# A change to a kernel

A Trainium2 kernel in raw Bass. Each change is traced through the code before it is run; then its result is given, and at the end why.

## The kernel

This version passes the check below. Parts that the changes do not touch are left out, as marked.

~~~python
import concourse.bass as bass
from concourse import mybir
from contextlib import ExitStack
import math
def xattn_moe_kernel(nc, x, ctx, mask, w_q, b_q, w_k, b_k, w_v, b_v, w_o, b_o,
                     w_p, sim, temp, w1, b1, w2, b2, out):
    f32, bf16, i32, u32 = mybir.dt.float32, mybir.dt.bfloat16, mybir.dt.int32, mybir.dt.uint32
    ALU, ACT, AX = mybir.AluOpType, mybir.ActivationFunctionType, mybir.AxisListType
    NB, S, D = x.shape
    SK = ctx.shape[1]
    NE, _, F = w1.shape
    H = 16
# ... lines 13 to 15 left out
    NTOK = NB * S
    NP = NB // 2
    TOPK = 2
# ... lines 19 to 28 left out
    PART = NB * 3 // 4
    N_TILES = (NTOK * TOPK + NE * (P - 1)) // P
    FULL_TILES = -(-(PART * S * TOPK - NE * (P - 1)) // P)
    PART_DONE = (PART * S * TOPK + NE * (P - 1)) // P
    PART_TILES = [FULL_TILES, N_TILES - FULL_TILES]
    ROW = 132
    SKIP = 1 << 20
    RING = 2
    FRING = 8
    N_CONSTS = 16
    N_ZEROS = 3
    AHEAD = 3
    DRAINED = 20
# ... lines 42 to 47 stand in the diff
    assert (NE - 1) * FC < 32
    lists = nc.dram_tensor("lists", (NE * REGION, ROW), f32, kind="Internal").ap()
    results = nc.dram_tensor("results", (TOPK * NTOK, D), f32, kind="Internal").ap()
    est = ExitStack()
    with est:
        def sb(name, shape, dt=f32):
            return est.enter_context(nc.sbuf_tensor(name, shape, dt))
        def sem(name):
            return est.enter_context(nc.semaphore(name))
        identf = sb("identf", [P, P])
        identb = sb("identb", [P, P], bf16)
# ... lines 59 to 66 left out
        dests = sb("dests", [P, NB, TOPK], i32)
# ... lines 68 to 122 left out
        x2 = sb("x2", [P, NB, D])
        rows = sb("rows", [P, RING, 2, TOPK, ROW])
# ... lines 125 to 130 left out
        diff = sb("diff", [P, NB])
        ohs = sb("ohs", [P, 2, TOPK, NE])
# ... lines 133 to 135 left out
        prod = sb("prod", [P, 2 * TOPK, NE])
        slots = sb("slots", [P, RING, 2 * TOPK], i32)
# ... lines 138 to 158 left out
        didx = sb("didx", [P, FRING], i32)
# ... lines 160 to 163 left out
        expd = sb("expd", [P, NB])
        den = sb("den", [P, NB])
        p1 = sb("p1", [P, NB])
        p2 = sb("p2", [P, NB])
        xt = sb("xt", [P, FRING, ROW])
        w1c = sb("w1c", [P, 2, F])
        xtT = sb("xtT", [P, 2, P])
        h = sb("h", [P, 2, F])
        hT = sb("hT", [P, 2, F])
        eo = sb("eo", [P, FRING, D])
        CH = 4
# ... lines 175 to 181 stand in the diff
        ps_t = est.enter_context(nc.psum_tensor("ps_t", [P, 2, 512], f32))
        ps_x = est.enter_context(nc.psum_tensor("ps_x", [P, 512], f32))
        ps_o = est.enter_context(nc.psum_tensor("ps_o", [P, 512], f32))
        tabs = [[bank[:, 512 - (n + 1) * PTT:512 - n * PTT] for n in range(3)] for bank in (ps_s[:, 0, :], ps_o)]
        assert HG * SK <= 512 - 3 * PTT
        l_w, l_sim, l_bqk, l_mask, l_rows, l_ffn = (
            sem(n) for n in ("l_w", "l_sim", "l_bqk", "l_mask", "l_rows", "l_ffn"))
        consts, filled, prefilled = sem("consts"), sem("filled"), sem("prefilled")
        wt_done, wt_copied, wpt_copied, simt_copied = (sem(n) for n in ("wt_done", "wt_copied", "wpt_copied", "simt_copied"))
        sim_sqd, sim_inv, sim_dir, simt_done, wgp_done, wgp_copied = (
            sem(n) for n in ("sim_sqd", "sim_inv", "sim_dir", "simt_done", "wgp_done", "wgp_copied"))
        mask_step, mask_ready, bvo_done, bo_ready = sem("mask_step"), sem("mask_ready"), sem("bvo_done"), sem("bo_ready")
        zeroed, itemp, headmask4_ready, bqs_ready = (sem(n) for n in ("zeroed", "itemp", "headmask4_ready", "bqs_ready"))
        x_loaded = [sem(f"x_loaded{r}") for r in range(RING)]
        c_loaded = [sem(f"c_loaded{r}") for r in range(RING)]
        scattered = [sem(f"scattered{r}") for r in range(RING)]
        names = ("bn1 ln1 bn2 ln2 var1 var2 n2_ready rs1 rs2 rn_ready xn_ready xb_ready xT_done xT_ready q_done q_ready cT_done cT_ready k_done k_ready "
                 "kbd_ready v_done v_ready s_done maxA max23 subA sub2 expA exp2 exp3 t0_done t1_done t2_done t3_done "
                 "t0_ready t1_ready t2_ready t3_ready sums_ready rec_ready recx_ready recT_done recT_ready av_done cx_ready "
                 "o_done x2_ready xn2_ready dest_ready xn2T_done xn2T_ready g_done sq_ready dots_ready "
                 "gv_ready top_ready idx_ready diff_ready ohs_ready sel_ready selmid_ready selsum_ready "
                 "rank_done rk_ready prod_ready slot_ready").split()
        E = {n: sem(n) for n in names}
# ... lines 205 to 222 stand in the diff
            assert known(b) or b.min_val >= 0
            if known(b):
                b = min(b, n - 1)
            if not known(b) or b >= 0:
                eng.wait_ge(s, b + 1)
        def after_b(eng, s, b):
            after(eng, s, b, NB)
        def after_tile(eng, s, j):
            after(eng, s, j, N_TILES)
        def settled(eng):
            eng.nop(nofuse=True)
        def after_dma(eng, ring, b, r, n=16):
            assert known(b) or b.min_val >= r
            if not known(b) or b >= 0:
                eng.wait_ge(ring[r], (b - r) * (n // len(ring)) + n)
        def steps(eng, step, first, last, lo, hi, body=RING, between=None):
            n = (hi - lo + 1) // body * body
            for i in range(first, lo + 1):
                if between is not None:
                    between(i)
                if i < lo:
                    step(i, i)
            with eng.Fori(lo, lo + n - body + 1, body) as i0:
                for u in range(body):
                    step(i0 + u, lo + u)
            for i in range(lo + n, last + 1):
                step(i, i)
        def has(i, k, n=NP):
            return not known(i) or 0 <= i + k < n
# ... lines 252 to 255 left out
        def _(sp):
            def step(J, m):
                r = m % RING
                if has(J, 0):
                    after(sp, E["xn_ready"], J - RING)
                    after(sp, E["xb_ready"], J - RING)
                    sp.dma_start(xin[:, r, :, :], (x[2 * J:2 * J + 2, :, :] if known(J) else x[bass.ds(J * 2, 2), :, :]
                                                   ).rearrange("a s d -> s a d")).then_inc(x_loaded[r], 16)
                    after(sp, E["cT_done"], J - RING)
                    sp.dma_start(cin[0:SK, r, :, :], (ctx[2 * J:2 * J + 2, :, :] if known(J) else ctx[bass.ds(J * 2, 2), :, :]
                                                      ).rearrange("a s d -> s a d")).then_inc(c_loaded[r], 16)
            step(0, 0)
            sp.dma_start(wnat[:, 1, :], w_k).then_inc(l_w, 16)
            sp.dma_start(wnat[:, 0, :], w_q).then_inc(l_w, 16)
            sp.dma_start(simn[:, :], sim).then_inc(l_sim, 16)
            sp.dma_start(b1n[:, :], b1.rearrange("e (c f) -> (e c) f", f=P)).then_inc(l_sim, 16)
            sp.dma_start(maski[:, :], mask.rearrange("a b q k -> (a b q) k")).then_inc(l_mask, 16)
            step(1, 1)
            sp.dma_start(w1s[:, :].rearrange("p (e f) -> p e f", e=NE), w1.rearrange("e d f -> d e f")).then_inc(l_ffn, 16)
            sp.dma_start(w2s[:, :].rearrange("p (e c d) -> p e c d", e=NE, c=FC),
                          w2.rearrange("e (c p) d -> p e c d", p=P)).then_inc(l_ffn, 16)
            sp.dma_start(b2s[:, :], b2.rearrange("e d -> (e d)").partition_broadcast(P)).then_inc(l_ffn, 16)
            steps(sp, step, RING, NP - 1, RING, NP - 1)
            sp.wait_ge(filled, 1)
            for e in range(NE):
                sp.dma_start(lists[e * REGION:e * REGION + P, :], fill[:, :]).then_inc(prefilled, 16)
            def rows_are_there(part, batches):
                for r in range(RING):
                    sp.wait_ge(scattered[r], batches // (2 * RING) * 16 * 2 * TOPK)
                sp.wait_ge(rows_ready, part + 1)
            sp.wait_ge(prefilled, 16 * NE)
# ... lines 287 to 294 stand in the diff
            early = PART_TILES[0] // FRING * FRING
            steps(sp, load_tile, 0, early - 1, FRING, early - 1, FRING)
            rows_are_there(1, NB)
            res = results.rearrange("(k c t p) d -> c k p t d", k=TOPK, t=CH, p=P)
            def all_returned(tiles):
                for r in range(FRING):
# ... lines 301 to 307 stand in the diff
            for j in range(late, max(N_TILES, late + PART // CH)):
                if j < N_TILES:
                    load_tile(j, j)
                if j < late + PART // CH:
                    load_results(j - late)
# ... lines 313 to 323 stand in the diff
            nc.gpsimd.memset(identf[:, :], 0.0).then_inc(consts, 1)
            nc.gpsimd.memset(onesb[:, :], 1.0).then_inc(consts, 1)
            nc.gpsimd.memset(headmask[:, :], 1.0).then_inc(consts, 1)
            nc.gpsimd.memset(neghalf[:, :], -0.5).then_inc(consts, 1)
            nc.gpsimd.memset(fill[:, :], 0.0).then_inc(consts, 1)
            nc.gpsimd.memset(selsum[:, 0, 0, :], 0.0).then_inc(consts, 1)
            pool.wait_ge(consts, 6)
            nc.gpsimd.affine_select(out=identf[:, :], in_=identf[:, :], compare_op=ALU.not_equal, fill=1.0, base=0,
                                    pattern=[[-1, P]], channel_multiplier=1).then_inc(consts, 1)
            nc.gpsimd.affine_select(out=headmask[:, :], in_=headmask[:, :], compare_op=ALU.is_ge, fill=0.0, base=0,
                                    pattern=[[-DH, H]], channel_multiplier=1).then_inc(consts, 1)
# ... lines 335 to 342 left out
            nc.gpsimd.iota(starts[:, 2, :, :], [[0, 2], [F, NE]], base=0, channel_multiplier=0,
                           allow_small_or_imprecise_dtypes=True).then_inc(consts, 1)
            nc.gpsimd.iota(list_base[:, :, :], [[0, 2], [REGION, NE]], base=P, channel_multiplier=0,
                           allow_small_or_imprecise_dtypes=True).then_inc(consts, 1)
            nc.gpsimd.iota(iota_p[:, :], [[1, 1]], base=0, channel_multiplier=1,
                           allow_small_or_imprecise_dtypes=True).then_inc(consts, 1)
            nc.gpsimd.iota(dests[:, :, :], [[P, NB], [NTOK, TOPK]], base=0, channel_multiplier=1).then_inc(consts, 1)
            nc.gpsimd.iota(fill[:, D:D + 1].bitcast(i32), [[1, 1]], base=SKIP, channel_multiplier=0).then_inc(filled, 1)
            pool.wait_ge(consts, N_CONSTS)
            pool.dma_start(bo_row[:, :], b_o.partition_broadcast(P)).then_inc(l_rows, 16)
# ... lines 353 to 365 stand in the diff
                r = m % RING
                after_dma(pool, scattered, J - RING, r, 16 * 2 * TOPK)
                settled(pool)
                nc.gpsimd.tensor_copy(rows[:, r, :, :, D:D + 1].rearrange("p s k o -> p (s k o)").bitcast(i32), pair(dests, J)
                                      ).then_inc(E["dest_ready"], 1)
            def similarity():
                pool.wait_ge(sim_sqd, 1)
                nc.gpsimd.tensor_scalar(sim_n2[:, 1:2], sim_n2[:, 0:1], NORM_EPS2, 1.0, ALU.max, ALU.mult).then_inc(sim_inv, 1)
                pool.wait_ge(sim_inv, 1)
                nc.gpsimd.tensor_tensor(sim_n2[:, 2:3], sim_n2[:, 1:2], neghalf[0:NE, :], ALU.pow).then_inc(sim_inv, 1)
                pool.wait_ge(sim_inv, 2)
                pool.wait_ge(itemp, 1)
                nc.gpsimd.tensor_tensor(sim_n2[:, 3:4], sim_n2[:, 2:3], invtemp[0:NE, :], ALU.mult).then_inc(sim_inv, 1)
            def first_power(J, m):
# ... lines 380 to 383 left out
                nc.gpsimd.tensor_scalar(ve1[:, :], mv1[:, r, :, 1], LN_EPS, 1.0, ALU.add, ALU.mult).then_inc(E["var1"], 1)
# ... lines 385 to 387 left out
            def second_power(J, m):
# ... lines 389 to 392 left out
                nc.gpsimd.tensor_scalar(ve2[:, :], mv2[:, r, :, 1], LN_EPS, 1.0, ALU.add, ALU.mult).then_inc(E["var2"], 1)
# ... lines 394 to 396 left out
            def gate_power(J, m):
# ... lines 398 to 401 left out
                nc.gpsimd.tensor_scalar(n2c[:, :], n2[:, r, :], NORM_EPS2, 1.0, ALU.max, ALU.mult).then_inc(E["n2_ready"], 1)
# ... lines 403 to 405 left out
            def first_norm(J, m):
# ... lines 407 to 410 left out
                for s in range(2):
                    last = nc.gpsimd.tensor_scalar(xn[:, s, :], xin[:, r, s, :], mv1[:, r, s, 0:1], rstd1[:, r, s:s + 1],
                                                   ALU.subtract, ALU.mult)
                last.then_inc(E["xn_ready"], 1)
            def residual_start(J, m):
                r = m % 2
                after_dma(pool, x_loaded, J, r)
                nc.gpsimd.tensor_tensor(pair(x2, J).rearrange("p (a n) -> p a n", a=2), xin[:, r, :, :],
                                        bo[:, :].unsqueeze(1).to_broadcast([P, 2, D]), ALU.add).then_inc(E["xb_ready"], 1)
            def keys_by_head(J, m):
                after(pool, E["k_ready"], J)
                after_b(pool, E["s_done"], J * 2 - 3)
                nc.gpsimd.tensor_tensor(kbd[:, m % 2, :, :, :], kT[:, :, :].unsqueeze(2).to_broadcast([P, 2, HG, SK]),
                                        headmask4[:, :].unsqueeze(1).unsqueeze(3).to_broadcast([P, 2, HG, SK]), ALU.mult
                                        ).then_inc(E["kbd_ready"], 1)
            def step(J, m):
# ... lines 427 to 439 left out
                if has(J, -2, NP - 2):
                    scatter(J - 2, m - 2, 1)
                if has(J, -1, NP - 1):
                    gate_power(J - 1, m - 1)
                if has(J, -2, NP - 2):
                    scatter(J - 2, m - 2, 0)
                if has(J, -1, NP - 2):
                    destinations(J - 1, m - 1)
                if has(J, 0):
                    second_power(J, m)
# ... lines 450 to 461 stand in the diff
                nc.gpsimd.indirect_dma_start(results, bass.IndirectOffsetOnAxis(ap=didx[:, r:r + 1], axis=0),
                                             eo[:, r, :], None, bounds_check=TOPK * NTOK - 1, oob_is_err=False
                                             ).then_inc(returned[r], 16)
# ... lines 465 to 484 stand in the diff
                for b in mine:
                    nc.gpsimd.tensor_tensor(x2[:, b, :], ys[:, c, 0, b % CH, :], x2[:, b, :], ALU.add).then_inc(pool_sum1, 1)
                for b in mine:
                    pool.wait_ge(pool_sum1, summed_before(b + 1, True))
                    nc.gpsimd.tensor_tensor(x2[:, b, :], ys[:, c, 1, b % CH, :], x2[:, b, :], ALU.add).then_inc(pool_sum2, 1)
        @block.tensor
        def _(pe):
            pe.wait_ge(l_w, 16 * 5)
            pe.wait_ge(consts, N_CONSTS)
            for n in range(4):
# ... lines 495 to 513 left out
            def scores(J, m, s):
# ... lines 515 to 518 left out
                for g in range(G):
                    rws = slice(g * QR, (g + 1) * QR)
# ... lines 521 to 578 left out
            def turn_context(J, m):
                r = m % 2
                after_dma(pe, c_loaded, J, r)
# ... lines 582 to 607 left out
            def step(J, m):
# ... lines 609 to 621 left out
                if known(J - 1) and J - 1 == PART // 2 + 3:
                    after_b(pe, E["subA"], 2 * (J - 1) - 1)
                    count_rows(PART // 2 - 1, ps_s[:, 0, 512 - NE:512])
# ... lines 625 to 651 left out
                if known(J - 2) and J - 2 == NP - 1:
                    after_b(pe, E["subA"], NB - 1)
# ... lines 654 to 746 left out
            steps(pe, step, 1, 17, 6, 14)
# ... lines 748 to 750 left out
            def tile(j, m):
                if has(j, 2, N_TILES):
                    r, q = m % 2, (m + 2) % FRING
                    after_dma(pe, xt_loaded, j + 2, q)
                    after_tile(pe, FE["xtT_ready"], j)
                    nc.tensor.transpose(ps_u[r][:, 0:P], xt[:, q, 0:D], identf[:, :]).then_inc(FE["xtT_done"], 1)
                if has(j, 1, N_TILES):
                    r = (m + 1) % 2
                    after_tile(pe, FE["xtT_ready"], j + 1)
                    after_tile(pe, FE["w1c_ready"], j + 1)
                    after_tile(pe, FE["h_ready"], j - 1)
# ... lines 762 to 764 left out
                    last.then_inc(FE["up_done"], 1)
                if has(j, -1, N_TILES):
# ... lines 767 to 770 left out
                    after_tile(pe, FE["act_ready"], j - 1)
                    after_tile(pe, FE["eo_ready"], b - 2)
# ... lines 773 to 775 left out
                    last.then_inc(FE["down_done"], 1)
            def between(j):
# ... lines 778 to 787 left out
                elif j == DRAINED - 1:
                    after(pe, E["rk_ready"], NP - 1)
                    count_rows(NP - 1, ps_x[:, 0:NE])
                elif j == DRAINED + 8:
                    after(pe, E["xn2T_ready"], NP - 1)
                    tables(1)
                elif j == DRAINED + 11:
                    pe.wait_ge(tab_ready, 5)
            steps(pe, tile, -2, N_TILES, DRAINED + 11, N_TILES - 3, FRING, between)
        @block.scalar
        def _(act):
# ... lines 799 to 804 left out
            nc.scalar.activation(warm[:, :], neghalf[:, :], ACT.Exp)
# ... lines 806 to 831 left out
            def exp_first(J, s):
                p = pr[:, s, 0:HA, :].rearrange("p h k -> p (h k)")
                after_b(act, E["subA"], J * 2 + s)
                nc.scalar.activation(p, p, ACT.Exp).then_inc(E["expA"], 1)
            def exp_second(J, s):
                p = pr[:, s, HA:HB, :].rearrange("p h k -> p (h k)")
                after_b(act, E["sub2"], J * 2 + s)
                nc.scalar.activation(p, p, ACT.Exp).then_inc(E["exp2"], 1)
            def exp_last(J, m, s):
# ... lines 841 to 846 left out
                for hd in range(HB, H):
                    last = nc.scalar.activation(pr[:, s, hd, :], ps_s[:, 3, (hd - HB) * SK:(hd - HB + 1) * SK], ACT.Exp,
# ... lines 849 to 928 left out
                if has(J, -2, NP - 1):
                    turned(J - 2)
                if has(J, -1):
                    probs_out(J - 1, 1, 2)
                if has(J, -1):
                    sums_out(J - 1)
            act.wait_ge(zeroed, N_ZEROS)
            act.wait_ge(bqs_ready, 1)
            step(-1, -1)
            act.wait_ge(wt_done, 2)
# ... lines 939 to 944 stand in the diff
                r = m % 2
                if has(j, 2, N_TILES):
                    b = j + 2
                    e = act.value_load(tab_w[0:1, b:b + 1] if known(b) else tab_w[0:1, bass.ds(b, 1)],
                                       min_val=0, max_val=(NE - 1) * F)
                    after_tile(act, FE["up_done"], j)
                    settled(act)
                    nc.scalar.activation(w1c[:, r, :], w1s[:, bass.ds(e, F)], ACT.Copy).then_inc(FE["w1c_ready"], 1)
                if has(j, 0, N_TILES):
                    after_tile(act, FE["h_ready"], j)
                    after_tile(act, FE["down_done"], j - 2)
                    nc.scalar.activation(hT[:, r, :], h[:, r, :], ACT.Gelu).then_inc(FE["act_ready"], 1)
            def between(j):
                if j == 4:
                    turned(NP - 1)
                elif j == 8:
                    gated(NP - 1, NP - 1)
                elif j == DRAINED + 11:
# ... lines 963 to 977 stand in the diff
            nc.vector.memset(ones16[:, :], 1.0).then_inc(zeroed, 1)
            nc.vector.memset(rows[:, :, :, :, :], 0.0).then_inc(zeroed, 1)
            dve.wait_ge(zeroed, N_ZEROS)
            dve.wait_ge(consts, N_CONSTS)
            nc.vector.tensor_reduce(headmask4[:, :], headmask[:, :].rearrange("p (g j) -> p j g", g=G), AX.X, ALU.add
                                    ).then_inc(headmask4_ready, 1)
            dve.wait_ge(l_bqk, 16 * 3)
            nc.vector.tensor_scalar(bqs[:, :], bq[:, :], SCALE, None, ALU.mult).then_inc(bqs_ready, 1)
            def bank(n, nb=1):
                return ps_s[:, n:n + nb, 0:HG * SK].rearrange("p n (h k) -> p n h k", k=SK)
# ... lines 988 to 994 left out
            def less_maximum(J, s, n):
# ... lines 996 to 1000 left out
                hd = slice(n * HG, (n + nb) * HG)
                nc.vector.tensor_tensor(pr[:, s, hd, :].rearrange("p (n h) k -> p n h k", h=HG), bank(n, nb),
                                        grouped(mx[:, s, hd]).unsqueeze(3).to_broadcast([P, nb, HG, SK]),
                                        ALU.add).then_inc(E["subA" if n == 0 else "sub2"], 1)
            def sum_most(J, m, s):
                after_b(dve, E["exp2"], J * 2 + s)
                nc.vector.tensor_reduce(sums[:, m % 2, s, 0:HB], pr[:, s, 0:HB, :], AX.X, ALU.add).then_inc(E["sums_ready"], 1)
            def reciprocals(J, m):
                after_b(dve, E["sums_ready"], J * 2 + 1)
                after_b(dve, E["exp3"], J * 2 + 1)
                nc.vector.reciprocal(rec[:, :], sums[:, m % 2, :, :].rearrange("p s h -> p (s h)")).then_inc(E["rec_ready"], 1)
# ... lines 1012 to 1016 left out
            def context(J):
# ... lines 1018 to 1020 left out
                nc.vector.tensor_tensor(cxT[:, :], ps_o[:, 0:256], recT[:, :], ALU.mult).then_inc(E["cx_ready"], 1)
            def residual(J):
                after(dve, E["o_done"], J)
                after(dve, E["xb_ready"], J)
                nc.vector.tensor_tensor(pair(x2, J), ps_o[:, 256:512], pair(x2, J), ALU.add).then_inc(E["x2_ready"], 1)
            def at(ap, b):
                return ap[:, b, :] if known(b) else ap[:, bass.ds(b, 1), :].rearrange("p a n -> p (a n)")
            def second_stats(J):
# ... lines 1029 to 1031 left out
                for s in range(2):
                    last = nc.vector.bn_stats(st2[:, s, :], at(x2, J * 2 + s))
# ... lines 1034 to 1041 left out
            def first_stats(J, m):
                after_dma(dve, x_loaded, J, m % RING)
# ... lines 1044 to 1055 left out
            def second_norm(J, m):
# ... lines 1057 to 1059 left out
                after_dma(dve, scattered, J - RING, m % RING, 16 * 2 * TOPK)
                for s in range(2):
                    last = nc.vector.tensor_scalar(rows[:, m % RING, s, :, 0:D], at(x2, J * 2 + s).unsqueeze(1).to_broadcast([P, TOPK, D]),
                                                   mv2[:, r, s, 0:1], rstd2[:, r, s:s + 1], ALU.subtract, ALU.mult)
                last.then_inc(E["xn2_ready"], 1)
            def gates(J, m):
# ... lines 1066 to 1068 left out
                for s in range(2):
                    last = nc.vector.tensor_scalar(gv[:, s, :], dots[:, s, :], rn[:, r, s:s + 1], MASKED, ALU.mult, ALU.max)
# ... lines 1071 to 1077 left out
            def best_places(J):
# ... lines 1079 to 1083 left out
                dcol = diff[:, 2 * J:2 * J + 2] if known(J) else diff[:, bass.ds(J * 2, 2)]
                nc.vector.tensor_tensor(dcol, top8[:, :, 1], top8[:, :, 0], ALU.subtract).then_inc(E["diff_ready"], 1)
            def one_hots(J):
                after(dve, E["idx_ready"], J)
                nc.vector.tensor_tensor(ohs[:, :, :, :], iota_e[:, 0:NE].unsqueeze(1).unsqueeze(1).to_broadcast([P, 2, TOPK, NE]),
                                        idx8[:, :, 0:TOPK].unsqueeze(3).to_broadcast([P, 2, TOPK, NE]), ALU.is_equal
                                        ).then_inc(E["ohs_ready"], 1)
            def chosen(J):
                after(dve, E["ohs_ready"], J)
                after(dve, E["rank_done"], J - 1)
                nc.vector.tensor_tensor(sel[:, :, :], ohs[:, :, 0, :], ohs[:, :, 1, :], ALU.add).then_inc(E["sel_ready"], 1)
            def chosen_sum(J, m):
# ... lines 1096 to 1098 left out
                nc.vector.tensor_tensor(selsum[:, r, 1, :], selsum[:, r, 0, :], sel[:, 0, :], ALU.add).then_inc(E["selmid_ready"], 1)
            def chosen_sums(J, m):
                r = m % 2
                after(dve, E["selmid_ready"], J)
                nc.vector.tensor_tensor(selsum[:, 1 - r, 0, :], selsum[:, r, 1, :], sel[:, 1, :], ALU.add).then_inc(E["selsum_ready"], 1)
            def ranks(J):
                after(dve, E["rank_done"], J)
                nc.vector.tensor_tensor(rk[:, :, :], ps_x[:, 0:2 * NE].rearrange("p (s e) -> p s e", s=2), list_base[:, :, :], ALU.add
                                        ).then_inc(E["rk_ready"], 1)
            def rows_of_lists(J):
                after(dve, E["rk_ready"], J)
                nc.vector.tensor_tensor(prod[:, :, :].rearrange("p (s k) e -> p s k e", s=2), ohs[:, :, :, :],
                                        rk[:, :, :].unsqueeze(2).to_broadcast([P, 2, TOPK, NE]), ALU.mult).then_inc(E["prod_ready"], 1)
            def rows_taken(J, m):
                after(dve, E["prod_ready"], J)
                with nc.allow_low_precision(reason="rows are whole numbers below 2**24, summed in float32"):
                    nc.vector.tensor_reduce(slots[:, m % RING, :], prod[:, :, :], AX.X, ALU.add).then_inc(E["slot_ready"], 1)
# ... lines 1116 to 1120 left out
            def tables(part, stage):
                if stage == 0:
# ... lines 1123 to 1132 left out
                if part == 0 and stage == 0:
                    written(nc.vector.tensor_copy(tiles_i[:, 0, 0, :], cnt0[:, :]),
                            nc.vector.tensor_scalar(tiles_i[:, 0, 1, :], cnt0[:, :], float(P - 1), None, ALU.add),
                            nc.vector.scalar_tensor_tensor(starts[:, 1, 0, :], cnt0[:, :], -float(P), list_base[:, 0, :],
                                                           ALU.add, ALU.add))
                elif part == 0 and stage == 1:
                    written(nc.vector.tensor_scalar(tiles_i[:, 1, :, :], tiles_i[:, 0, :, :], P.bit_length() - 1, None,
                                                    ALU.arith_shift_right))
                elif part == 0 and stage == 2:
                    written(nc.vector.tensor_copy(tiles0[:, :, :], tiles_i[:, 1, :, :]))
                elif part == 0 and stage == 3:
                    written(nc.vector.tensor_tensor_scan(cum[:, 0:W], ones16[:, 0:W], now, 0.0, ALU.mult, ALU.add))
                elif part == 1 and stage == 0:
                    written(nc.vector.tensor_copy(cnt[:, :], ps_x[:, 0:NE]))
                elif part == 1 and stage == 1:
                    written(nc.vector.tensor_scalar(tiles_i[:, 0, 0, :], cnt[:, :], float(P - 1), None, ALU.add),
                            nc.vector.scalar_tensor_tensor(starts[:, 1, :, :], cnt[:, :].unsqueeze(1).to_broadcast([P, 2, NE]),
                                                           -float(P), list_base[:, :, :], ALU.add, ALU.add))
                elif part == 1 and stage == 2:
                    written(nc.vector.tensor_scalar(tiles_i[:, 1, 0, :], tiles_i[:, 0, 0, :], P.bit_length() - 1, None,
                                                    ALU.arith_shift_right))
                elif part == 1 and stage == 3:
                    written(nc.vector.tensor_copy(tiles1[:, :], tiles_i[:, 1, 0, :]))
                elif part == 1 and stage == 4:
# ... lines 1157 to 1159 left out
                elif part == 1 and stage == 5:
                    written(nc.vector.tensor_tensor_scan(cum[:, :], ones16[:, :], todo[:, :], 0.0, ALU.mult, ALU.add),
                            nc.vector.tensor_tensor(upto[:, :], done[:, :], todo[:, :], ALU.add))
                elif stage == HEADS[part]:
                    written(nc.vector.tensor_tensor(ahead[:, 0:W], now, cum[:, 0:W], ALU.subtract),
                            nc.vector.tensor_scalar(cmp[:, 0:W], cum[:, 0:W], iota_p[:, 0:1], None, ALU.is_le))
                elif stage == HEADS[part] + 1:
                    written(nc.vector.scalar_tensor_tensor(twice(starts[:, 0, :, :]), ahead[:, 0:W], float(P),
                                                           twice(list_base[:, :, :]), ALU.mult, ALU.add),
                            nc.vector.tensor_reduce(which[:, :], cmp[:, 0:W], AX.X, ALU.add))
                    if part == 0:
                        written(nc.vector.tensor_scalar(upto[:, 0:NE], ahead[:, 0:NE], float(FULL_TILES), 0.0, ALU.add, ALU.max))
                elif stage == HEADS[part] + 2:
# ... lines 1173 to 1175 left out
                elif stage == HEADS[part] + 3:
                    written(nc.vector.tensor_tensor(start_oh[:, :, 0:W], starts[:, :, :, :].rearrange("p n a e -> p n (a e)")[:, :, 0:W],
                                                    oh_t[:, 0:W].unsqueeze(1).to_broadcast([P, 3, W]), ALU.mult))
                elif stage == HEADS[part] + 4:
                    written(nc.vector.tensor_reduce(start[:, :], start_oh[:, :, 0:W], AX.X, ALU.add))
                elif stage == HEADS[part] + 5:
                    written(nc.vector.scalar_tensor_tensor(first[:, :], iota_p[:, :], float(P), start[:, 0:1], ALU.mult, ALU.add))
                elif stage == HEADS[part] + 6:
                    nc.vector.tensor_copy(cols[:, 0:1], start[:, 2:3]).then_inc(cols_ready, 1)
                    nc.vector.tensor_tensor(cols[:, 1:2], first[:, :], start[:, 1:2], ALU.min).then_inc(cols_ready, 1)
                elif stage == HEADS[part] + 7:
# ... lines 1187 to 1189 left out
            def table_rows(part):
# ... lines 1191 to 1193 left out
                nc.vector.tensor_scalar(bias_at[:, a:z], tabs[part][0][0:1, 0:z - a], float(FC) / F, None, ALU.mult
# ... lines 1195 to 1197 left out
                nc.vector.tensor_scalar(skip[:, a:z], tabs[part][2][:, 0:z - a], iota_p[:, 0:1], float(SKIP), ALU.is_gt, ALU.mult
# ... lines 1199 to 1203 left out
                nc.vector.scalar_tensor_tensor(tab_b[:, a:z], bias_at[:, a - AHEAD:z - AHEAD], 32.0, bias_at[:, a:z],
                                               ALU.mult, ALU.add).then_inc(tab_ready, 1)
# ... lines 1206 to 1208 left out
            def step(J, m):
# ... lines 1210 to 1241 left out
                if known(J - 0) and J - 0 == PART // 2 + 3:
# ... lines 1243 to 1245 left out
                if known(J) and J == PART // 2 + 3 + 0:
# ... lines 1247 to 1249 left out
                if known(J) and J == PART // 2 + 3 + 0:
# ... lines 1251 to 1253 left out
                if known(J) and J == PART // 2 + 3 + 0:
# ... lines 1255 to 1257 left out
                if known(J) and J == PART // 2 + 3 + 0:
# ... lines 1259 to 1261 left out
                if known(J) and J == PART // 2 + 3 + 0:
# ... lines 1263 to 1265 left out
                if known(J) and J == PART // 2 + 3 + 0:
# ... lines 1267 to 1269 left out
                if known(J) and J == PART // 2 + 3 + 0:
# ... lines 1271 to 1273 left out
                if known(J) and J == PART // 2 + 3 + 0:
# ... lines 1275 to 1277 left out
                if known(J) and J == PART // 2 + 3 + 0:
# ... lines 1279 to 1283 left out
                if known(J) and J == PART // 2 + 3 + 0:
# ... lines 1285 to 1287 left out
                if known(J) and J == PART // 2 + 3 + 0:
# ... lines 1289 to 1291 left out
                if known(J) and J == PART // 2 + 3 + 0:
# ... lines 1293 to 1297 left out
            nc.vector.tensor_scalar(negb[:, :, :], maski[:, :].unsqueeze(1).to_broadcast([P, HG, SK]), 0.0, MASKED,
                                    ALU.is_equal, ALU.mult).then_inc(mask_ready, 1)
# ... lines 1300 to 1303 left out
            nc.vector.reciprocal(anyk[:, 1:2], anyk[:, 0:1]).then_inc(mask_step, 1)
            dve.wait_ge(mask_step, 3)
            nc.vector.tensor_scalar(anyk[:, 2:3], anyk[:, 1:2], 0.0, None, ALU.mult).then_inc(mask_step, 1)
            step(-1, -1)
            dve.wait_ge(mask_step, 4)
            dve.wait_ge(l_rows, 16 * 2)
            nc.vector.reciprocal(invtemp[:, :], tempc[:, :]).then_inc(itemp, 1)
            dve.wait_ge(bvo_done, 1)
            nc.vector.scalar_tensor_tensor(bo[:, :], bo_row[:, :], anyk[:, 2:3], ps_t[:, 0, 0:D], ALU.add, ALU.add).then_inc(bo_ready, 1)
            steps(dve, step, 0, 17, 6, 13)
            dve.wait_ge(tab_ready, 3)
# ... lines 1315 to 1320 stand in the diff
                    both = dve.value_load(tab_b[0:1, t:t + 1] if known(t) else tab_b[0:1, bass.ds(t, 1)],
                                          min_val=0, max_val=33 * (NE - 1) * FC)
                    e1, e2 = both % 32, both // 32 * (D // FC)
                if has(j, -1, N_TILES):
                    q = (m - 1) % FRING
                    after_dma(dve, returned, j - 1 - FRING, q)
                    after_tile(dve, FE["down_done"], j - 1)
                    nc.vector.tensor_tensor(eo[:, q, :], ps_s[:, 2 + (m - 1) % 2, 0:D], b2s[:, bass.ds(e2, D)], ALU.add
                                            ).then_inc(FE["eo_ready"], 1)
                if has(j, 3, N_TILES):
                    r = (m + 1) % 2
# ... lines 1332 to 1337 stand in the diff
                    after_tile(dve, FE["up_done"], j + 2)
                    nc.vector.tensor_tensor(h[:, r, :].rearrange("p (c t) -> p c t", c=FC),
                                            ps_s[:, r, :].rearrange("p (c t) -> p c t", c=FC),
                                            b1T[:, bass.ds(e1, FC)].unsqueeze(2).to_broadcast([P, FC, P]), ALU.add
                                            ).then_inc(FE["h_ready"], 1)
            def between(j):
                if j == 0:
                    second_norm(NP - 1, NP - 1)
                    gates(NP - 2, NP - 2)
                    best(NP - 2)
                elif j == 1:
                    best_places(NP - 2)
                    one_hots(NP - 2)
                elif j == 2:
# ... lines 1352 to 1357 stand in the diff
                    rows_of_lists(NP - 2)
                    rows_taken(NP - 2, NP - 2)
                elif j == 12:
                    gates(NP - 1, NP - 1)
                    best(NP - 1)
                elif j == 13:
                    best_places(NP - 1)
                    one_hots(NP - 1)
                elif j == 14:
                    chosen(NP - 1)
                    chosen_sum(NP - 1, NP - 1)
                    chosen_sums(NP - 1, NP - 1)
                elif j == 17:
                    ranks(NP - 1)
                elif j == 18:
                    rows_of_lists(NP - 1)
                    rows_taken(NP - 1, NP - 1)
                elif DRAINED <= j < DRAINED + 7:
                    for stage in range((j - DRAINED) * 2, (j - DRAINED) * 2 + 2):
                        tables(1, stage)
                elif j == DRAINED + 8:
                    table_rows(1)
# ... lines 1380 to 1403 stand in the diff
_OUTS = [((32, 128, 128), 'float32')]
def kernel(**inputs):
    import numpy as _np
    import concourse.bacc as _bacc
    from concourse import mybir as _mybir
    from concourse.bass_utils import run_bass_kernel_spmd as _run
    nc = _bacc.Bacc("TRN2", target_bir_lowering=False, num_devices=1)
    arrays, args = {}, []
    for name in _INS:
        a = _np.ascontiguousarray(inputs[name])
# ... lines 1414 to 1422 left out
~~~

## The check

Each version is built for the chip and then run in the instruction-level simulator with its race detector on. The run must end, and the outputs must be finite and agree with the reference within bounds. A version can fail by a data race, a semaphore race, a deadlock, NaN or inf, wrong values, a read of memory that it has not written, or a refusal by the build. The simulator fills memory that was never written with NaN and refuses most reads of bytes that still belong to an earlier tile. The race detector takes semaphore waits and drains, with what follows from them, as order. Queue order serves between TensorE's matmuls and transposes, except in the row-tile case below; on another engine it does not order a compute instruction's write after an earlier compute instruction's read, whatever the distance. It also counts as data races, when nothing orders them, two engines on one PSUM bank and 32-partition quadrant, reads included; two matmuls from different row tiles of one tiling mode into one bank and quadrant; and two Pool instructions in which different Q7 cores both read or both write the same 16 partitions, the cores being counted from each operand's start partition. A wait on an engine's compute instruction covers its earlier compute instructions. Most reads of SBUF or PSUM bytes last written under another tensor's name are refused, padding included.

## Change 1, to the kernel above

~~~diff
--- before.py
+++ after.py
@@ -42,6 +42,8 @@
     HEADS = (4, 6)
     TAB_STAGES = [n + 8 for n in HEADS]
     PTT = 64
+    EARLY = 8
+    POOL_OF_8 = (2, 5, 7)
     assert NB % 4 == 0 and PART % 4 == 0 and max(PART_TILES) + AHEAD <= PTT
     assert HG * SK <= 512 and HG == 4
     TT = N_TILES + AHEAD
@@ -175,7 +177,7 @@
         ys = sb("ys", [P, NB // CH, TOPK, CH, D])
         warm = sb("warm", [P, 1])
         def on_pool(b):
-            return b % 8 in (2, 5, 7)
+            return b >= EARLY and b % 8 in POOL_OF_8
         def summed_before(b, pool):
             return sum(on_pool(n) == pool for n in range(b))
         ps_s = est.enter_context(nc.psum_tensor("ps_s", [P, 4, 512], f32))
@@ -205,18 +207,21 @@
         cnt_done, cnt_copied, tab_step, cols_ready, rows_ready, again_ready, again_T, skip_ready, tab_ready, p_step, bias_step = (
             sem(n) for n in ("cnt_done", "cnt_copied", "tab_step", "cols_ready", "rows_ready", "again_ready", "again_T", "skip_ready",
                              "tab_ready", "p_step", "bias_step"))
+        exp_ready, all_given = sem("exp_ready"), sem("all_given")
         xt_loaded = [sem(f"xt_loaded{r}") for r in range(FRING)]
         returned = [sem(f"returned{r}") for r in range(FRING)]
         fnames = "xtT_done xtT_ready didx_ready w1c_ready up_done h_ready act_ready down_done eo_ready".split()
         FE = {n: sem(n) for n in fnames}
-        y_loaded = [sem("y_loaded_part0")] + [sem(f"y_loaded{c}") for c in range(PART // CH, NB // CH)]
+        y_loaded = [sem(f"y_loaded{c}") for c in range(NB // CH)]
         sum1, sum2, weighted, pool_sum1, pool_sum2, stored = (
             sem(n) for n in ("sum1", "sum2", "weighted", "pool_sum1", "pool_sum2", "stored"))
         def after_y(eng, c):
-            if c < PART // CH:
-                eng.wait_ge(y_loaded[0], 16 * TOPK * (PART // CH))
-            else:
-                eng.wait_ge(y_loaded[c - PART // CH + 1], 16 * TOPK)
+            eng.wait_ge(y_loaded[c], 16 * TOPK)
+        def store(eng, c):
+            eng.wait_ge(sum2, summed_before(CH * (c + 1), False))
+            eng.wait_ge(pool_sum2, summed_before(CH * (c + 1), True))
+            eng.dma_start(out[c * CH:(c + 1) * CH, :, :].rearrange("t p d -> p t d"), x2[:, c * CH:(c + 1) * CH, :]
+                          ).then_inc(stored, 16)
         def known(b):
             return isinstance(b, int)
         def after(eng, s, b, n=NP):
@@ -287,8 +292,8 @@
             rows_are_there(0, PART)
             def load_tile(j, m):
                 r = m % FRING
-                after(sp, FE["xtT_done"], j - FRING)
-                after_dma(sp, returned, j - FRING, r)
+                after_tile(sp, FE["xtT_done"], j - FRING)
+                after_tile(sp, FE["didx_ready"], j - FRING)
                 row = sp.value_load(tab_r[0:1, j:j + 1] if known(j) else tab_r[0:1, bass.ds(j, 1)],
                                     min_val=0, max_val=NE * REGION - P)
                 sp.dma_start(xt[:, r, :], lists[bass.ds(row, P), :]).then_inc(xt_loaded[r], 16)
@@ -301,7 +306,7 @@
                     sp.wait_ge(returned[r], len(range(r, tiles, FRING)) * 16)
             def load_results(c):
                 for k in range(TOPK):
-                    sp.dma_start(ys[:, c, k, :, :], res[c, k]).then_inc(y_loaded[max(0, c - PART // CH + 1)], 16)
+                    sp.dma_start(ys[:, c, k, :, :], res[c, k]).then_inc(y_loaded[c], 16)
             late = PART_DONE + FRING + 1
             steps(sp, load_tile, early, late - 1, early, late - 1, FRING)
             all_returned(PART_DONE)
@@ -313,11 +318,8 @@
             all_returned(N_TILES)
             for c in range(PART // CH, NB // CH):
                 load_results(c)
-            for c in range(NB // CH):
-                sp.wait_ge(sum2, summed_before(CH * (c + 1), False))
-                sp.wait_ge(pool_sum2, summed_before(CH * (c + 1), True))
-                sp.dma_start(out[c * CH:(c + 1) * CH, :, :].rearrange("t p d -> p t d"), x2[:, c * CH:(c + 1) * CH, :]
-                             ).then_inc(stored, 16)
+            for c in range(PART // CH, NB // CH):
+                store(sp, c)
             sp.wait_ge(stored, 16 * (NB // CH))
         @block.gpsimd
         def _(pool):
@@ -353,13 +355,13 @@
             pool.dma_start(tempc[:, :], temp.partition_broadcast(P)).then_inc(l_rows, 16)
             pool.wait_ge(zeroed, N_ZEROS)
             pool.wait_ge(headmask4_ready, 1)
-            def scatter(J, m, s):
+            def scatter(J, m, s, ks=range(TOPK)):
                 r = m % RING
                 after(pool, E["dest_ready"], J)
                 after(pool, E["xn2_ready"], J)
                 after(pool, E["slot_ready"], J)
                 settled(pool)
-                for k in range(TOPK):
+                for k in ks:
                     nc.gpsimd.indirect_dma_start(lists, bass.IndirectOffsetOnAxis(ap=slots[:, r, s * TOPK + k:s * TOPK + k + 1], axis=0),
                                                  rows[:, r, s, k, :], None).then_inc(scattered[r], 16)
             def destinations(J, m):
@@ -450,12 +452,16 @@
             step(-2, -2)
             step(-1, -1)
             steps(pool, step, 0, 15, 4, 13)
-            def give_back(j, m):
+            def places(j, m):
                 r = m % FRING
                 after_dma(pool, xt_loaded, j, r)
                 after_dma(pool, returned, j - FRING, r)
                 nc.gpsimd.tensor_tensor(didx[:, r:r + 1], xt[:, r, D:D + 1].bitcast(i32), skip[:, j:j + 1] if known(j) else
                                         skip[:, bass.ds(j, 1)], ALU.add).then_inc(FE["didx_ready"], 1)
+            def give_back(j, m):
+                r = m % FRING
+                if has(j, 1, N_TILES):
+                    places(j + 1, m + 1)
                 after_tile(pool, FE["didx_ready"], j)
                 after_tile(pool, FE["eo_ready"], j)
                 settled(pool)
@@ -465,20 +471,18 @@
             def between(j):
                 if j == 9:
                     gate_power(NP - 1, NP - 1)
-                elif j == 10:
-                    scatter(NP - 2, NP - 2, 0)
-                elif j == 13:
-                    scatter(NP - 2, NP - 2, 1)
-                elif j == 21:
-                    scatter(NP - 1, NP - 1, 0)
-                elif j == 24:
-                    scatter(NP - 1, NP - 1, 1)
+                elif 10 <= j < 14:
+                    scatter(NP - 2, NP - 2, (j - 10) // TOPK, [(j - 10) % TOPK])
+                elif 21 <= j < 25:
+                    scatter(NP - 1, NP - 1, (j - 21) // TOPK, [(j - 21) % TOPK])
                 elif j == DRAINED + 11:
                     pool.wait_ge(skip_ready, 2)
             destinations(NP - 2, NP - 2)
             destinations(NP - 1, NP - 1)
             pool.wait_ge(skip_ready, 1)
-            steps(pool, give_back, 0, N_TILES - 1, DRAINED + 11, N_TILES - 1, FRING, between)
+            places(0, 0)
+            steps(pool, give_back, 0, N_TILES - 1, DRAINED + 11, N_TILES - 2, FRING, between)
+            nc.gpsimd.memset(warm[:, :], 0.0).then_inc(all_given, 1)
             for c in range(NB // CH):
                 mine = [b for b in range(c * CH, (c + 1) * CH) if on_pool(b)]
                 pool.wait_ge(weighted, TOPK * summed_before(CH * (c + 1), True))
@@ -939,6 +943,8 @@
             nc.scalar.activation(wg[:, 0:D], ps_t[:, 1, 0:P], ACT.Copy).then_inc(wpt_copied, 1)
             nc.scalar.activation(b1T[:, 0:NE * FC], ps_t[:, 1, P:P + NE * FC], ACT.Copy).then_inc(wpt_copied, 1)
             steps(act, step, 0, 17, 5, 14)
+            act.wait_ge(E["diff_ready"], PART // 2)
+            nc.scalar.activation(expd[:, 0:PART], diff[:, 0:PART], ACT.Exp).then_inc(exp_ready, 1)
             act.wait_ge(l_ffn, 16 * 3)
             act.wait_ge(tab_ready, 3)
             def tile(j, m):
@@ -963,15 +969,22 @@
                     act.wait_ge(tab_ready, 5)
             steps(act, tile, -2, N_TILES - 1, DRAINED + 11, N_TILES - 3, FRING, between)
             act.wait_ge(E["diff_ready"], NP)
-            nc.scalar.activation(expd[:, :], diff[:, :], ACT.Exp).then_inc(p_step, 1)
-            act.wait_ge(p_step, 5)
-            for c in range(NB // CH):
+            nc.scalar.activation(expd[:, PART:NB], diff[:, PART:NB], ACT.Exp).then_inc(exp_ready, 1)
+            def weigh(c):
                 after_y(act, c)
                 for b in range(c * CH, (c + 1) * CH):
                     if on_pool(b):
                         for k, p in enumerate((p1, p2)):
                             y = ys[:, c, k, b % CH, :]
                             nc.scalar.activation(y, y, ACT.Copy, scale=p[:, b:b + 1]).then_inc(weighted, 1)
+            act.wait_ge(p_step, 3)
+            for c in range(PART // CH):
+                weigh(c)
+            for c in range(PART // CH):
+                store(act, c)
+            act.wait_ge(p_step, 6)
+            for c in range(PART // CH, NB // CH):
+                weigh(c)
         @block.vector
         def _(dve):
             nc.vector.memset(vpad[:, :, :, :], 0.0).then_inc(zeroed, 1)
@@ -1315,6 +1328,24 @@
             dve.wait_ge(wpt_copied, 2)
             dve.wait_ge(l_ffn, 16 * 3)
             ps_u = [ps_t[:, 0, :], ps_t[:, 1, :]]
+            def chances(part, stage):
+                s = slice(0, PART) if part == 0 else slice(PART, NB)
+                if stage == 0:
+                    dve.wait_ge(exp_ready, part + 1)
+                    nc.vector.tensor_scalar(den[:, s], expd[:, s], 1.0, None, ALU.add).then_inc(p_step, 1)
+                elif stage == 1:
+                    dve.wait_ge(p_step, 3 * part + 1)
+                    nc.vector.reciprocal(p1[:, s], den[:, s]).then_inc(p_step, 1)
+                else:
+                    dve.wait_ge(p_step, 3 * part + 2)
+                    nc.vector.tensor_tensor(p2[:, s], expd[:, s], p1[:, s], ALU.mult).then_inc(p_step, 1)
+            def first_sum(b):
+                nc.vector.scalar_tensor_tensor(x2[:, b, :], ys[:, b // CH, 0, b % CH, :], p1[:, b:b + 1], x2[:, b, :],
+                                               ALU.mult, ALU.add).then_inc(sum1, 1)
+            def second_sum(b):
+                dve.wait_ge(sum1, summed_before(b + 1, False))
+                nc.vector.scalar_tensor_tensor(x2[:, b, :], ys[:, b // CH, 1, b % CH, :], p2[:, b:b + 1], x2[:, b, :],
+                                               ALU.mult, ALU.add).then_inc(sum2, 1)
             def tile(j, m):
                 t = j - 1 + AHEAD
                 if has(j, -1, N_TILES) or has(t, 0, N_TILES):
@@ -1332,6 +1363,15 @@
                     after_tile(dve, FE["up_done"], j + 1)
                     after_tile(dve, FE["xtT_done"], j + 3)
                     nc.vector.tensor_copy(xtT[:, r, :], ps_u[r][:, 0:P]).then_inc(FE["xtT_ready"], 1)
+                if known(j) and j >= N_TILES - EARLY:
+                    b = j - (N_TILES - EARLY)
+                    if b == 0:
+                        dve.wait_ge(p_step, 3)
+                    if b % CH == 0:
+                        after_y(dve, b // CH)
+                    first_sum(b)
+                    if b > 0:
+                        second_sum(b - 1)
                 if has(j, 2, N_TILES):
                     r = m % 2
                     after_tile(dve, FE["act_ready"], j)
@@ -1352,6 +1392,8 @@
                     chosen(NP - 2)
                     chosen_sum(NP - 2, NP - 2)
                     chosen_sums(NP - 2, NP - 2)
+                elif 7 <= j < 10:
+                    chances(0, j - 7)
                 elif j == 5:
                     ranks(NP - 2)
                 elif j == 6:
@@ -1380,24 +1422,17 @@
                 elif j == DRAINED + 11:
                     dve.wait_ge(tab_ready, 5)
             steps(dve, tile, -3, N_TILES, DRAINED + 11, N_TILES - 4, FRING, between)
-            nc.vector.memset(den[:, :], 1.0).then_inc(p_step, 1)
-            dve.wait_ge(p_step, 2)
-            nc.vector.tensor_tensor(den[:, :], den[:, :], expd[:, :], ALU.add).then_inc(p_step, 1)
-            dve.wait_ge(p_step, 3)
-            nc.vector.reciprocal(p1[:, :], den[:, :]).then_inc(p_step, 1)
-            dve.wait_ge(p_step, 4)
-            nc.vector.tensor_tensor(p2[:, :], expd[:, :], p1[:, :], ALU.mult).then_inc(p_step, 1)
-            dve.wait_ge(p_step, 5)
-            for c in range(NB // CH):
+            for stage in range(3):
+                chances(1, stage)
+            dve.wait_ge(all_given, 1)
+            second_sum(EARLY - 1)
+            for c in range(EARLY // CH, NB // CH):
                 mine = [b for b in range(c * CH, (c + 1) * CH) if not on_pool(b)]
                 after_y(dve, c)
                 for b in mine:
-                    nc.vector.scalar_tensor_tensor(x2[:, b, :], ys[:, c, 0, b % CH, :], p1[:, b:b + 1], x2[:, b, :],
-                                                   ALU.mult, ALU.add).then_inc(sum1, 1)
+                    first_sum(b)
                 for b in mine:
-                    dve.wait_ge(sum1, summed_before(b + 1, False))
-                    nc.vector.scalar_tensor_tensor(x2[:, b, :], ys[:, c, 1, b % CH, :], p2[:, b:b + 1], x2[:, b, :],
-                                                   ALU.mult, ALU.add).then_inc(sum2, 1)
+                    second_sum(b)
 _INS = ['x', 'ctx_1024', 'mask_1x1xSxS2_ik0', 'L0_xattn_W_q', 'L0_xattn_b_q', 'L0_xattn_W_k', 'L0_xattn_b_k',
         'L0_xattn_W_v', 'L0_xattn_b_v', 'L0_xattn_W_o', 'L0_xattn_b_o', 'L0_ffn_Wp', 'L0_ffn_sim_matrix',
         'L0_ffn_temperature', 'L0_ffn_W1', 'L0_ffn_b1', 'L0_ffn_W2', 'L0_ffn_b2']
~~~

### Trace

1. The hunks in order.
- Constants EARLY=8 and POOL_OF_8; on_pool is now false for b<8.
- New semaphores exp_ready and all_given; y_loaded becomes one per chunk; store(eng, c) is factored out, touching x2, out, sum2, pool_sum2 and stored.
- load_tile waits on didx_ready instead of returned; load_results uses y_loaded[c].
- SP stores only chunks 6 and 7.
- Pool: scatter takes ks; give_back is split into places (didx, xt, skip) and the rest; the scatters are spread over more between points; a memset of warm increments all_given.
- ScalarE: expd is written in two column ranges; weigh(c) is split around store(act, c).
- VectorE: chances, first_sum and second_sum are added; early sums go inside tile; the tail after steps is rewritten.

2. Numbers. The output shape gives NB=32, S=D=128, hence NP=16 and PART=24. The lines that set NE are left out. NE=8 and FC=4 fit the assert `(NE - 1) * FC < 32`. Then N_TILES=(8192+1016)//128=71, PART_DONE=7160//128=55, FULL_TILES=41 and late=64.

3. Does dropping the wait on returned in load_tile expose xt? The readers of xt[:, r] are the PE transpose, covered by xtT_done, and the tensor_tensor in places, covered by didx_ready at j-8. The scatter source is eo, not xt. Reuse of didx is held by `after_dma(pool, returned, j - FRING, r)`. Both readers remain ordered.

4. Pool pipeline. places(0, 0) runs before the loop, and give_back(j) issues places(j+1). With lo=31, hi=70-1=69 and body 8, n=39//8*8=32, so the loop covers 31..62 and the tail 63..70. has(70, 1, 71) is false, so each place is computed once. places(j+1) waits for the return of tile j-7, whose DMA was issued earlier. No cycle forms.

5. Split scatters. Points 10..13 give (s,k)=(0,0),(0,1),(1,0),(1,1); 21..24 do the same for the last pair. Each still adds 16 to scattered[r], so each total is unchanged.

6. Chances. ScalarE writes expd[:, 0:24] after diff_ready>=12 and before its tiles. VectorE computes den, p1 and p2 at points 7, 8 and 9, with p_step going 1, 2, 3, and waits 1 and 2 between them. Part 1 waits for 4 and 5. The consumers wait for 3 and 6. These counts match.

7. y loads. SP waits all_returned(55), then interleaves load_results(0..5) with load_tile(64..69). The tile loads wait only on didx_ready and xtT_done of j-8, so VectorE waiting on y_loaded[0] at j=63 blocks nothing those loads need: load_results(0) follows load_tile(64), which needs only tile 56. This closes as no deadlock.

8. Which b does the early block see? The call is `steps(dve, tile, -3, N_TILES, DRAINED + 11, N_TILES - 4, FRING, between)`, so lo=31, hi=67 and n=37//8*8=32. The loop covers 31..62, then `for i in range(lo + n, last + 1)` gives i=63..71 with last=71. The guard is `known(j) and j >= N_TILES - EARLY`, with no upper bound. j=63 gives b=0: first_sum(0). j=67 gives b=4: the y wait for chunk 1, first_sum(4), second_sum(3). j=70 gives b=7: first_sum(7), second_sum(6). j=71 gives b=8: after_y(dve, 2), first_sum(8), second_sum(7).
The trip at j=71 is real, since has(71, -1, 71) needs it for the last eo. It depends on last=N_TILES alone, not on NE.

9. What does the tail do next? It runs chances(1, ·), waits for all_given, and issues `second_sum(EARLY - 1)`, which is b=7 again. The loop then starts at c=2 with mine=[8, 9, 11] (b=10 belongs to Pool), issuing first_sum(8) again. x2[:, 7] receives its second term twice and x2[:, 8] its first term twice. Are the duplicates themselves ordered against the originals? The wait p_step>=4 is met by a later VectorE instruction and covers the earlier ones, so that pair is ordered.

10. Counts after the duplicates. sum1 is 9 after j=71, then 10 with the second first_sum(8), 11 with b=9 and 12 with b=11. second_sum(8) waits for summed_before(9, False)=9, which already held before the repeated first_sum(8) was issued. The read of x2[:, 8] therefore has no wait after that write. Similarly second_sum(11) waits for 11, which b=9 meets, while first_sum(11) is the twelfth. The Trainium skill's VectorE page says that the pipeline drain does not make a same-engine read after write safe without a semaphore. Both pairs are unordered on every schedule.

11. Stores. `store(act, 1)` waits for sum2>=8, which the first second_sum(7) meets. Its DMA reads x2[:, 4:8] while the duplicate second_sum(7) writes x2[:, 7], and VectorE never waits on stored. For c=2 the target is 11, and sum2 reaches 11 at b=9 (8, duplicate 9, b=8 10, b=9 11), before second_sum(11). These are further unordered accesses.

12. Remaining places. stored collects from two queues but is waited on only at its full total of 128. weigh(2) changes only ys of b=10, so the stray first_sum(8) does not meet it. All sum1 and sum2 increments come from VectorE, so no wait is met by competing engines. The memset of warm follows Pool waits that depend on ScalarE's later work.

13. Weighing. The duplicated b=8 trip would leave wrong values, but the shifted counts make accesses to x2 unordered on every schedule, and the race detector should meet those before any comparison. The forecast is a data race on x2 around the final sums and stores.

Verdict before the run: it fails with a data race (chance of passing: 3 in 100).

### Result

The version failed with a data race.

~~~text
RaceCondition: Single-core race (core 0)
WRITE(x2) without proper synchronization with prior op READ(x2) that updates stored to 32, but this WRITE only waited on stored >= 0. The prior op is SDMA packets on HWDGE queue of Activation (qActDynamicHW) engines 0,1,2,3,4,5,6,7,8,9,10,11,12,13,14,15 (#7 on engine 0).
Prior Instruction I-7672 : ACT DMACopy wait:S[pool_sum2]>=0 out=[dt.float32@out_0_dram_set+65536:[[128, 128], [16384, 4], [1, 128]]] in=[dt.float32@x2_set+512:[[4096, 128], [128, 4], [1, 128]]] queue=qActDynamicHW mode=Copy oob_is_err=True cce_op=AluOpType.bypass single_packet=False ant_dge_precooked=True  update:S[stored]+=16
Current Instruction I-10443 : DVE TensorScalarPtr wait:S[sum1]>=8 out=[dt.float32@x2_set+896:[[4096, 128], [1, 128]]] in=[dt.float32@ys_set+1920:[[8192, 128], [1, 128]], dt.float32@p2_set+7:[[32, 128], [1, 1]], dt.float32@x2_set+896:[[4096, 128], [1, 128]]] op0=AluOpType.mult reverse0=False op1=AluOpType.add reverse1=False apply_transpose=False is_tensor_scalar_addr=False is_scalar_tensor_tensor=True is_tensor_tensor_scan=False negate_second_output=False  update:S[sum2]++1
~~~

## Trying a fix

Step 11 found this pair: I-7672 is `store(act, 1)` reading from x2+512, I-10443 the second `second_sum(7)` writing x2+896 after sum1>=8. Step 8's unbounded guard causes it; bounding it by `N_TILES` removes both duplicates and keeps the tail's `second_sum(EARLY - 1)`.

~~~diff
--- before.py
+++ after.py
@@ -1364,5 +1364,5 @@
                     after_tile(dve, FE["xtT_done"], j + 3)
                     nc.vector.tensor_copy(xtT[:, r, :], ps_u[r][:, 0:P]).then_inc(FE["xtT_ready"], 1)
-                if known(j) and j >= N_TILES - EARLY:
+                if known(j) and N_TILES - EARLY <= j < N_TILES:
                     b = j - (N_TILES - EARLY)
                     if b == 0:
~~~

With the bound, j=63 to 70 give b=0 to 7, and j=71 only writes the last eo. The tail then issues each remaining sum once, so sum1 and sum2 agree again with `summed_before` and the stores wait for the right writes. For b>=24, p2 is covered by the wait on a later first sum. No wait loses its producer; the remaining risk is a hidden fault in the tail, which the failed run never reached. Chance of passing: 90 in 100.

The patched version passed the check.

The run confirms the bound (not run on a chip). The failed run had in fact reached the tail: I-10443 is the tail's own `second_sum(EARLY - 1)`. The bound cures the fault: each sum is issued once, no wait is added, and the early sums stay in `tile`, all but `second_sum(7)`, which the change gave to the tail, so nothing of the change is given up. The guard could instead stay open and the tail drop its `second_sum(EARLY - 1)` and its `first_sum(8)`, at the cost of a special case there.

## Why change 1 failed

A store that waits for a count is safe only if every write to its rows is ordered before its reads, by the increments that it counted, by another wait or by an explicit drain, or ordered after them. Before the change `first_sum` and `second_sum` did not exist: the tail issued both terms once per b, and `summed_before` matched.

A chip would be harmed (not run): x2[:, 8, :] is issued its first term twice, and x2[:, 7, :] may be stored with its second term doubled or half updated.

The trace in hindsight. The forecast before the first run was right. Step 8 decided it with the j=71 trip, and steps 9 and 11 led to the reported pair. Step 6 is false in "The consumers wait for 3 and 6": only ScalarE waits for p_step 6. The VectorE tail has no such wait, and its reads of the second part of p2 are covered by its waits for later VectorE increments of sum1. Step 2 is false in "The lines that set NE are left out": `NE, _, F = w1.shape` is printed. What is not printed is the shape of `w1`, so N_TILES, PART_DONE, FULL_TILES and late in step 2 and the trip numbers of the fix rest on the assumed NE=8, but the fault needs only last = N_TILES. The read-after-write pairs of step 10 and the chunk 2 store of step 11 recount correctly but the message does not name them; the patched version has neither, since the counts no longer shift. Step 10 leaves out further such pairs: `second_sum(9)` waits for sum1 >= 10, which the repeated `first_sum(8)` meets, while `first_sum(9)` is the eleventh increment, and in the later chunks too each second sum waits for one increment too few.

To carry over. When early work is folded into a software-pipelined loop under a lower bound on the index, run the guard on the loop's drain trips as well, and check that the tail does not issue the same items again: a repeat writes after the counts that covered the first issue, and it shifts the counts of later waits.
